# A change to a kernel

A Trainium2 kernel in raw Bass. Each change is traced through the code before it is run; then its result is given, and at the end why.

## The inputs

The reference program's inputs, by name, type and shape:

~~~text
x: float32 [64, 32, 256]
ctx_1024: float32 [64, 257, 256]
mask_Bx1xSxS2_bf0: bool [64, 1, 32, 257]
L0_xattn_q_w: float32 [256, 256]
L0_xattn_q_b: float32 [256]
L0_xattn_k_w: float32 [256, 256]
L0_xattn_k_b: float32 [256]
L0_xattn_v_w: float32 [256, 256]
L0_xattn_v_b: float32 [256]
L0_xattn_o_w: float32 [256, 256]
L0_xattn_o_b: float32 [256]
L0_attn_Wq: float32 [256, 256]
L0_attn_bq: float32 [256]
L0_attn_Wk: float32 [256, 256]
L0_attn_bk: float32 [256]
L0_attn_Wv: float32 [256, 256]
L0_attn_bv: float32 [256]
L0_attn_Wo: float32 [256, 256]
L0_attn_bo: float32 [256]
L0_ffn_weight: float8_e4m3fn [256, 256]
L0_ffn_weight_scale: float32 []
L0_ffn_bias: float32 [256]
L1_xattn_w_q: float32 [256, 256]
L1_xattn_b_q: float32 [256]
L1_xattn_w_k: float32 [256, 256]
L1_xattn_b_k: float32 [256]
L1_xattn_w_v: float32 [256, 256]
L1_xattn_b_v: float32 [256]
L1_xattn_w_o: float32 [256, 256]
L1_xattn_b_o: float32 [256]
L1_attn_gate_w1: float32 [256, 64]
L1_attn_gate_b1: float32 [64]
L1_attn_gate_w2: float32 [64, 32]
L1_attn_gate_b2: float32 [32]
L1_attn_U_w: float32 [256, 32]
L1_attn_V_w: float32 [256, 32]
L1_attn_conv_w: float32 [256, 3]
L1_attn_out_w: float32 [32, 256]
L1_attn_out_b: float32 [256]
L1_ffn_router_w: float32 [256, 8]
L1_ffn_router_b: float32 [8]
L1_ffn_sw1: float32 [256, 512]
L1_ffn_sb1: float32 [512]
L1_ffn_sw2: float32 [512, 256]
L1_ffn_sb2: float32 [256]
L1_ffn_rw1: float32 [8, 256, 512]
L1_ffn_rb1: float32 [8, 512]
L1_ffn_rw2: float32 [8, 512, 256]
L1_ffn_rb2: float32 [8, 256]
~~~

## The kernel

This version passes the check below. Parts that the changes do not touch are left out, as marked.

~~~python
from contextlib import ExitStack
import numpy as np
import concourse.bass as bass
from concourse import mybir
F32 = mybir.dt.float32
F32R = mybir.dt.float32r
BF16 = mybir.dt.bfloat16
I32 = mybir.dt.int32
U8 = mybir.dt.uint8
FP8 = mybir.dt.float8e4
ALU = mybir.AluOpType
ACT = mybir.ActivationFunctionType
AX = mybir.AxisListType
B, S, D = 64, 32, 256
SK = 257
SP = SK + SK % 2
P = 128
NT = B * S // P
BT = P // S
H, DH = 16, 16
G = H // BT
L = BT
LAST = 32 + 2 * G
KC = D // P
U = 4
R, GH = 32, 64
E, HID = 8, 512
EX = E + 1
HM = HID // P
TG = 4
EPS = 1e-5
MASKED = -1e30
CAUSAL = -1e9
def build(nc, a):
    with ExitStack() as ctx:
        def sb(name, shape, dt=F32):
            return ctx.enter_context(nc.sbuf_tensor(name, shape, dt))
        def sem(name):
            return ctx.enter_context(nc.semaphore(name))
        class Scratch(ExitStack):
            def __call__(self, name, shape, dt=F32):
                return self.enter_context(nc.sbuf_tensor(name, shape, dt))
        psum = ctx.enter_context(nc.psum_tensor("psum", [P, 8, 512], F32))
# ... lines 44 to 57 left out
        chain = sem("chain")
        chained = [0]
        passed = {}
        def hold(eng, semaphore, count):
            if eng not in passed:
                passed[eng] = sem(f"passed_{len(passed)}")
            eng.wait_ge(semaphore, count)
            eng.sem_inc(passed[eng], 1)
        def link(dve, ins, n=1):
            ins.then_inc(chain, 1)
            chained[0] += 1
            dve.wait_ge(chain, chained[0])
        layers = ["xattn0", "attn0", "ffn0", "xattn1", "mix1", "moe1"]
        var_ready, sqrt_ready, rstd_ready = sem("var_ready"), sem("sqrt_ready"), sem("rstd_ready")
        def dve_variance(dve):
            mean, var, tmp = ln_mv[:, :, 0], ln_mv[:, :, 1], ln_tmp[:, 0, :]
            link(dve, nc.vector.tensor_tensor(tmp, bn_out[:, :, 1], bn_out[:, :, 4], ALU.subtract))
            link(dve, nc.vector.tensor_tensor(mean, bn_out[:, :, 1], bn_out[:, :, 4], ALU.add))
            link(dve, nc.vector.tensor_scalar(mean, mean, 0.5, None, ALU.mult))
            link(dve, nc.vector.scalar_tensor_tensor(out=tmp, in0=tmp, scalar=0.25, in1=tmp, op0=ALU.mult, op1=ALU.mult))
            link(dve, nc.vector.tensor_tensor(var, bn_out[:, :, 2], bn_out[:, :, 5], ALU.add))
            nc.vector.scalar_tensor_tensor(out=var, in0=var, scalar=1.0 / D, in1=tmp, op0=ALU.mult,
                                           op1=ALU.add).then_inc(var_ready, 1)
        def act_sqrt(act, n):
            nc.scalar.preload_act_table(ACT.Sqrt)
            act.wait_ge(var_ready, layers.index(n) + 1)
            nc.scalar.activation(ln_tmp[:, 0, :], ln_mv[:, :, 1], ACT.Sqrt, bias=eps[:, 0:1]).then_inc(sqrt_ready, 1)
        def dve_rstd(dve, n):
            dve.wait_ge(sqrt_ready, layers.index(n) + 1)
            r, s = ln_rstd[:, :], ln_tmp[:, 1, :]
            link(dve, nc.vector.reciprocal(r, ln_tmp[:, 0, :]))
            link(dve, nc.vector.scalar_tensor_tensor(out=s, in0=ln_mv[:, :, 1], scalar=eps[:, 0:1], in1=r,
                                                     op0=ALU.add, op1=ALU.mult))
            link(dve, nc.vector.tensor_tensor(s, s, r, ALU.mult))
            link(dve, nc.vector.tensor_scalar(s, s, -0.5, 1.5, ALU.mult, ALU.add))
            ins = nc.vector.tensor_tensor(r, r, s, ALU.mult)
            ins.then_inc(rstd_ready, 1)
            dve.wait_ge(rstd_ready, layers.index(n) + 1)
        def dve_normalise(t, out):
            return nc.vector.tensor_scalar(out, x[:, t, :], ln_mv[:, t, 0:1], ln_rstd[:, bass.ds(t, 1)],
                                           ALU.subtract, ALU.mult)
        class Small:
            def __init__(self, name, cross):
                self.name, self.cross = name, cross
# ... lines 102 to 121 left out
        def bank(u, k):
            return psum[:, 2 * u + k, :]
        def steps(eng, step):
            for s in range(U):
                step(lambda d: (s - d, (s - d) % U), lambda d: s - d >= 0)
            with eng.Fori(1, NT // U) as i:
                for u in range(U):
                    step(lambda d: (U * i + u - d, (u - d) % U), lambda d: True)
            for s in range(NT, NT + U):
                step(lambda d: (s - d, (s - d) % U), lambda d: s - d < NT)
        def small_tensor(pe, c):
# ... lines 133 to 139 left out
            def scores(u, r):
                nc.tensor.matmul(bank(u, r)[:, 0:D], ident_b[:], causal_b[:].unsqueeze(1).broadcast_to([P, D // S, S]),
                                 start=True, stop=False, skip_group_check=True)
                for k in range(KC):
                    for b in range(BT):
                        j = k * BT + b
                        mm = nc.tensor.matmul(bank(u, r)[:, j * S:(j + 1) * S], sm_qbd[64 * r:64 * r + 64, u, k, b, :],
                                              sm_kT[64 * r:64 * r + 64, u, k, b * S:(b + 1) * S],
                                              start=False, stop=(j == KC * BT - 1), skip_group_check=True)
                return mm
            def step(n, live):
# ... lines 151 to 166 left out
                if live(1):
                    t, u = n(1)
                    pe.wait_ge(sm["xT_ready"], first + t + 1)
                    if not (isinstance(t, int) and t < U):
                        pe.wait_ge(sm["x_updated"], first + t - U + 1)
                    if c.cross:
# ... lines 173 to 260 left out
        def spread_heads(copy, src, dst):
            for r in range(2):
                for rb in range(2):
                    v = src[64 * rb:64 * rb + 64, 0:D].rearrange("p (bb j r q) -> p r bb j q", bb=BT // 2, j=L // 2, r=2)[:, r]
                    w = dst[64 * r:64 * r + 64].rearrange("p j (bb rb) q -> p rb bb j q", rb=2)[:, rb]
                    ins = copy(w, v)
            return ins
        def small_vector(dve, c):
# ... lines 269 to 273 left out
            def step(n, live):
# ... lines 275 to 289 left out
                if live(1):
# ... lines 291 to 297 left out
                    sn3 = sm_sind[:].rearrange("p s (h d) -> p (s h) d", d=DH)
                    wide = [P, 2 * H, DH]
                    half = [P, 2 * H, DH // 2]
                    nc.vector.tensor_tensor(cs3, qk3, rope_cos[:].unsqueeze(1).broadcast_to(wide), ALU.mult).then_inc(sm["rope_parts"], 1)
                    nc.vector.tensor_tensor(sn3[:, :, 0:8], qk3[:, :, 8:16],
                                            rope_sin[:, 0:8].unsqueeze(1).broadcast_to(half), ALU.mult).then_inc(sm["rope_parts"], 1)
# ... lines 304 to 333 left out
        def spread_queries(eng, dst, src):
            return eng.tensor_tensor(
                dst.rearrange("p b (l q) -> p b l q", l=L),
                src.rearrange("p (b q) -> p b q", b=BT).unsqueeze(2).broadcast_to([P, BT, L, S]),
                head_scale[:].unsqueeze(1).unsqueeze(3).broadcast_to([P, BT, L, S]), ALU.mult)
        def pick_heads(src, rinv, dst):
            for l in range(L):
                q = slice(S * l, S * l + S)
                v = src[q].rearrange("p k (j l d) -> p l (k j) d", l=L, d=DH)[:, l]
                r = rinv[q].unsqueeze(2).broadcast_to([S, rinv.shape[1], DH])
                o = dst[q]
                if len(o.shape) == 4:
                    v, r = (z.rearrange("p (g b) d -> p g b d", g=G) for z in (v, r))
                ins = nc.vector.tensor_tensor(o, v, r, ALU.mult)
            return ins
        def row_stats(dve, t, updated, count, stats):
            hold(dve, updated, count)
            nc.vector.bn_stats(bn_out[:, t, :], x[:, t, :]).then_inc(stats, 1)
        def pool_bias(pool, norm_ready, x_biased, bias_ready, b_o, before=0):
            pool.wait_ge(bias_ready, 1)
            with pool.Fori(0, NT) as t:
                pool.wait_ge(norm_ready, before + t + 1)
                nc.gpsimd.tensor_tensor(x[:, t, :], x[:, t, :], b_o, ALU.add).then_inc(x_biased, 1)
# ... lines 357 to 364 left out
        ROUNDS = NT // U
        def ffn_weights(dve):
            dve.wait_ge(f8["weights_loaded"], 16 * 3)
            link(dve, nc.vector.tensor_copy(f8_int[:], f8_bits[:]))
            link(dve, nc.vector.tensor_scalar(f8_mag[:], f8_int[:], 127, None, ALU.bitwise_and))
            link(dve, nc.vector.tensor_scalar(f8_high[:], f8_mag[:], 120.0, None, ALU.is_ge))
            link(dve, nc.vector.scalar_tensor_tensor(out=f8_byte[:], in0=f8_high[:], scalar=-8.0, in1=f8_int[:],
                                                     op0=ALU.mult, op1=ALU.add))
            nc.vector.scalar_tensor_tensor(out=f8_w[:].rearrange("p k n -> p (k n)"), in0=f8_high[:], scalar=1.0,
                                           in1=f8_byte[:].bitcast(FP8), op0=ALU.add, op1=ALU.mult).then_inc(f8["w_ready"], 1)
# ... lines 375 to 378 left out
            def scales(i):
                for u in range(U):
                    dve.wait_ge(f8["norm_ready"], U * i + u + 1)
                    nc.vector.tensor_reduce(f8_amax[:, u:u + 1], f8_xn[:, i % 2, u, :], AX.X, ALU.max,
                                            apply_absolute_value=True).then_inc(f8["amax_ready"], 1)
                dve.wait_ge(f8["amax_ready"], U * (i + 1))
                nc.vector.tensor_scalar(f8_scale[:], f8_amax[:], 1e-12, 1.0 / 448.0, ALU.max, ALU.mult).then_inc(f8["scale_ready"], 1)
                dve.wait_ge(f8["scale_ready"], i + 1)
                nc.vector.reciprocal(f8_inv[:], f8_scale[:]).then_inc(f8["inv_ready"], 1)
                nc.vector.tensor_scalar(f8_total[:, i % 2, :], f8_scale[:], f8_ws[:, 0:1], None, ALU.mult).then_inc(f8["total_ready"], 1)
            def outputs(i):
                dve.wait_ge(f8["total_ready"], i + 1)
                for u in range(U):
                    t = U * i + u
                    dve.wait_ge(f8["out_done"], t + 1)
                    dve.wait_ge(f8["x_biased"], t + 1)
                    nc.vector.scalar_tensor_tensor(out=x[:, t, :], in0=bank(u, 1)[:, 0:D], scalar=f8_total[:, i % 2, u:u + 1],
                                                   in1=x[:, t, :], op0=ALU.mult, op1=ALU.add).then_inc(f8["x_updated"], 1)
                for u in range(U):
                    row_stats(dve, U * i + u, f8["x_updated"], U * i + u + 1, f8["stats_ready"])
# ... lines 399 to 419 left out
        def ffn_pool(pool):
            pool.wait_ge(f8["w_ready"], 1)
            for i in range(ROUNDS):
                for u in range(U):
                    t = U * i + u
                    pool.wait_ge(f8["norm_ready"], t + 1)
                    nc.gpsimd.tensor_tensor(x[:, t, :], x[:, t, :], f8_bias[:], ALU.add).then_inc(f8["x_biased"], 1)
                for u in range(U):
                    pool.wait_ge(f8["magic_ready"], U * i + u + 1)
                    v = f8_xn[:, i % 2, u, :]
                    nc.gpsimd.tensor_tensor(v, v, f8_magic[:, u, :], ALU.add).then_inc(f8["added"], 1)
# ... lines 431 to 447 left out
            def normalise(i):
                for u in range(U):
                    t = U * i + u
                    nc.scalar.activation(f8_xn[:, i % 2, u, :], x[:, t, :], ACT.Identity, bias=f8_shift[:, t:t + 1],
                                         scale=ln_rstd[:, t:t + 1]).then_inc(f8["norm_ready"], 1)
            def scale(i):
                act.wait_ge(f8["inv_ready"], i + 1)
                for u in range(U):
                    v = f8_xn[:, i % 2, u, :]
                    nc.scalar.activation(v, v, ACT.Identity, scale=f8_inv[:, u:u + 1]).then_inc(f8["scaled"], 1)
# ... lines 458 to 487 left out
        J = BT * G
# ... lines 489 to 523 left out
        def context_high(act, t, par, k):
            act.wait_ge(x1["ctx_loaded"], 16 * (t + 1))
            nc.scalar.activation(x1_cs[par][0][:, k, :], x1_ctx[:, k, :], ACT.Copy).then_inc(x1["ctx_high"], 1)
        def mask(act, t, par):
            act.wait_ge(x1["mask_loaded"], 16 * (t + 1))
            nc.scalar.activation(x1_mask[par][:, :, 0:SK], x1_mask8[:], ACT.Copy).then_inc(x1["mask_ready"], 1)
        def queries_high(act, t):
            nc.scalar.activation(x1_qhigh[:].rearrange("p h g c -> p g h c"),
                                 x1_qT[:, :, bass.ds(t * P, P)].rearrange("p g (h c) -> p g h c", h=2),
                                 ACT.Copy).then_inc(x1["q_high"], 1)
# ... lines 534 to 554 left out
        ORDER = [(0, "k0", 1, 0), (1, "k1", 1, 0), (2, "plT", 1, -1), (3, "v", 1, 0),
# ... lines 556 to 558 left out
        PIECES = len(ORDER)
        LEAD = 13
        HJ = J // 2
        STACK = 2 * 32 + HJ
        def kv_bank(n):
            return psum[:, n % 2, :]
        def place(kind, b=0):
            return next(n for n, (_, k, bb, _) in enumerate(ORDER) if (k, bb) == (kind, b))
        def kv_count(n, t):
            return PIECES // 2 * (t + 1) + n // 2 - (LEAD // 2 - n % 2)
        def kv_free(eng, n, t):
            eng.wait_ge(x1[f"kv{n % 2}_free"], kv_count(n, t))
        def kv_done(eng, n, t):
            eng.wait_ge(x1[f"kv{n % 2}_done"], kv_count(n, t))
        def kv_taken(eng, n, t):
            eng.wait_ge(x1[f"kv{n % 2}_free"], kv_count(n, t) + 1)
        def x1_tiles(eng, tile):
            tile(0, 0, False, True, True)
            with eng.Fori(0, (NT - 2) // 2) as i:
                for n in range(2):
                    tile(2 * i + (1 + n), (1 + n) % 2, True, True, True)
            tile(NT - 1, (NT - 1) % 2, True, True, False)
            tile(NT, NT % 2, True, False, False)
        def exact(out, pairs, first, last, **kw):
            for n, (v, w) in enumerate(pairs):
                mm = nc.tensor.matmul(out, v, w, start=(first and n == 0), stop=(last and n == len(pairs) - 1), **kw)
            return mm
        def parts(v, w):
            return ((v[0], w[0]), (v[0], w[1]), (v[1], w[0]))
        def x1_piece(pe, n, t, par):
            _, kind, b, whose = ORDER[n]
            ct = x1_cs[(par + 1) % 2 if whose == 1 else par]
            out = kv_bank(n)
            if kind == "k0" and b == 0:
                pe.wait_ge(x1["ctx_split"], t + 1 + 1)
            kv_free(pe, n, t)
# ... lines 595 to 598 left out
            elif kind in ("k0", "k1"):
                m = slice(int(kind[1]) * P, int(kind[1]) * P + P)
                for k in range(KC):
                    mm = exact(out[:, 0:SP], parts([w[:, k, m] for w in x1_wks], [c[:, k, b * SP:(b + 1) * SP] for c in ct]),
# ... lines 603 to 621 left out
        def x1_no_piece(pe, n, t):
            kv_free(pe, n, t)
            pe.sem_inc(x1[f"kv{n % 2}_done"], 1)
            pe.sem_inc(x1[f"kv{n % 2}_free"], 1)
        def x1_tensor(pe):
# ... lines 627 to 635 left out
            def last_key(t, h):
                kv_taken(pe, place("plT", h), t)
                nc.tensor.matmul(psum[:, 6 + h, :], x1_plT[:], x1_vlbd[:, h, :, :].rearrange("p j d -> p (j d)"),
                                 start=False, stop=True, skip_group_check=True).then_inc(x1["last_done"], 1)
            def tile(t, par, before, own, after):
                there = {-1: before, 0: own, 1: after}
                for s in range(J):
# ... lines 643 to 666 left out
                    if before if s < 3 else own:
# ... lines 668 to 672 left out
                        for c in range(2):
                            mm = nc.tensor.matmul(psum[:, 6 + b // 2, (b % 2) * D + g * 64:(b % 2) * D + (g + 1) * 64],
                                                  x1_pT[:, j % 2, c, :], x1_v[:, b % 2, c, g * 64:(g + 1) * 64],
                                                  start=(b % 2 == 0 and g == 0 and c == 0), stop=False, skip_group_check=True)
                        mm.then_inc(x1["pv_done"], 1)
                    for n, (at, _, _, whose) in enumerate(ORDER):
                        if at == s:
                            if there[whose]:
                                x1_piece(pe, n, t, par)
                            else:
                                x1_no_piece(pe, n, t)
                    if s == 4 and before:
                        last_key(t, 1)
                    if s == 12 and own:
                        pe.wait_ge(x1["vlbd_ready"], t + 1)
                        last_key(t, 0)
            x1_tiles(pe, tile)
        def x1_scalar(act):
            nc.scalar.preload_act_table(ACT.Exp)
            def take(n, t):
                _, kind, b, _ = ORDER[n]
                if kind in ("k0", "k1"):
                    m = int(kind[1])
                    hold(act, x1[f"kv{n % 2}_done"], kv_count(n, t))
                    for r in range(2):
# ... lines 698 to 705 left out
                elif kind == "vl":
                    if not (isinstance(t, int) and t < 0):
                        act.wait_ge(x1["vlbd_ready"], t + 1)
                    kv_done(act, n, t)
# ... lines 710 to 722 left out
            def tile(t, par, before, own, after):
                there = {-1: before, 0: own, 1: after}
                for s in range(J):
# ... lines 726 to 739 left out
                    for n, (at, _, _, whose) in enumerate(ORDER):
                        if at == s and there[whose]:
                            take(n, t)
            x1_tiles(act, tile)
        def x1_vector(dve):
            dve.wait_ge(x1["x_biased"], NT)
            def take(n, t):
                _, kind, b, whose = ORDER[n]
                freed = x1[f"kv{n % 2}_free"]
                if kind in ("k0", "k1"):
                    m = int(kind[1])
                    dve.wait_ge(x1["k_high"], 2 * BT * (t + whose) + 2 * b + m + 1)
                    for r in range(2):
# ... lines 753 to 776 left out
            def inverse(h, n):
                c = slice(h * HJ, (h + 1) * HJ)
                nc.vector.tensor_scalar(x1_void[:, c], x1_nmax[:, c], 1e10, 0.0, ALU.mult, ALU.mult)
                nc.vector.reciprocal(x1_rinv[:, c], x1_sum[:, c]).then_inc(x1["rinv_ready"], 1)
                dve.wait_ge(x1["rinv_ready"], 2 * n + 1)
                nc.vector.tensor_tensor(x1_rinv[:, c], x1_rinv[:, c], x1_void[:, c], ALU.add).then_inc(x1["rinv_ready"], 1)
            def heads(h, n):
                dve.wait_ge(x1["rinv_ready"], 2 * n + 2)
                dve.wait_ge(x1["last_done"], n + 1)
                c = slice(h * HJ, (h + 1) * HJ)
                pick_heads(psum[:, 6 + h:7 + h, :], x1_rinv[:, c], x1_o[:, c, :]).then_inc(x1["heads_ready"], 1)
            for n in range(LEAD, PIECES):
                if ORDER[n][3] == 1 and ORDER[n][1] != "vl":
                    take(n, -1)
            def tile(t, par, before, own, after):
                there = {-1: before, 0: own, 1: after}
                for s in range(J):
# ... lines 794 to 803 left out
                    for n, (at, _, _, whose) in enumerate(ORDER):
                        if at == s - 1 and there[whose]:
                            take(n, t)
                    if s == 0 and own:
                        take(place("vl"), t - 1)
                    if s == 3 and before:
                        dve.wait_ge(x1["exp_ready"], J * t)
                        inverse(1, 2 * t - 1)
                    if s == 4 and before:
                        heads(1, 2 * t - 1)
                    if s == 11 and own:
                        dve.wait_ge(x1["exp_ready"], J * t + HJ)
                        inverse(0, 2 * t)
                    if s == 12 and own:
                        heads(0, 2 * t)
                    if s == 15 and before:
                        n = place("out")
                        hold(dve, x1[f"kv{n % 2}_free"], kv_count(n, t) + 1)
# ... lines 822 to 825 left out
        def x1_pool_weights(pool):
            pool.wait_ge(x1["weights_loaded"], 16 * 8)
            pool.wait_ge(var_ready, layers.index("xattn1") + 1)
            for v in x1_mask:
                nc.gpsimd.memset(v[:], 0.0).then_inc(x1["zeroed"], 1)
            for v in (x1_plT, x1_vls):
                nc.gpsimd.memset(v[:].bitcast(F32), 0.0).then_inc(x1["zeroed"], 1)
            for w, (high, low) in ((x1_wk, x1_wks), (x1_wv, x1_wvs)):
                nc.gpsimd.tensor_copy(high[:], w[:]).then_inc(x1["w_split"], 1)
                pool.wait_ge(x1["w_split"], 1 if w is x1_wk else 3)
                nc.gpsimd.tensor_tensor(low[:], w[:], high[:].bitcast(F32), ALU.subtract).then_inc(x1["w_split"], 1)
        def x1_context(pool, t, par):
            high, low = x1_cs[par]
            pool.wait_ge(x1["ctx_high"], KC * (t + 1))
            nc.gpsimd.tensor_tensor(low[:], x1_ctx[:], high[:].bitcast(F32), ALU.subtract).then_inc(x1["ctx_split"], 1)
        def x1_pool(pool):
            def queries(t):
                own = x1_qT[:, :, bass.ds(t * P, P)].rearrange("p g (h c) -> p g h c", h=2)
                hold(pool, x1["q_high"], t + 1)
                nc.gpsimd.tensor_tensor(x1_qlow[:].rearrange("p h g c -> p g h c"), own, x1_qhigh[:].rearrange("p h g c -> p g h c").bitcast(F32),
                                        ALU.subtract).then_inc(x1["q_low"], 1)
            def spread(t, h):
                if h == 0:
                    pool.wait_ge(x1["q_low"], t + 1)
                for dst, src in ((x1_qh, x1_qhigh), (x1_ql, x1_qlow)):
                    shape = [P, 2 * G, L, S]
                    ins = nc.gpsimd.tensor_tensor(
                        dst[:, h].rearrange("p g b (l q) -> p (g b) l q", l=L),
                        src[:, h].rearrange("p g (b q) -> p (g b) q", b=2).unsqueeze(2).broadcast_to(shape),
                        head_scale[:].unsqueeze(1).unsqueeze(3).broadcast_to(shape), ALU.mult)
                ins.then_inc(x1["qbd_ready"], 1)
# ... lines 857 to 890 left out
        mx = {s: sem(f"mix1_{s}") for s in (
            "weights_loaded", "taps_ready", "bias_ready", "norm_ready", "xT_done", "xT_ready", "huv_done", "h_ready",
            "gate_done", "gate_ready", "sum_ready", "gu_ready", "glob_ready", "out_done", "x_biased", "x_updated", "stats_ready")}
        def turned(u):
            return psum[:, 5 + 2 * (u // 2), (u % 2) * D:(u % 2 + 1) * D]
        def mix_vector(dve):
# ... lines 897 to 905 left out
            def normalise(i):
                if i > 0:
                    dve.wait_ge(mx["xT_done"], U * i)
                for u in range(U):
                    dve_normalise(U * i + u, sm_xn[:, u, :]).then_inc(mx["norm_ready"], 1)
            normalise(0)
            for i in range(ROUNDS):
# ... lines 913 to 917 left out
                nc.vector.tensor_tensor_scan(mx_sum[on_u, :], mx_keep[on_v, :], psum[on_v, 1, :], 0.0, ALU.mult,
                                             ALU.add).then_inc(mx["sum_ready"], 1)
                dve.wait_ge(mx["gate_ready"], i + 1)
                nc.vector.tensor_tensor(mx_gu[on_u, :], psum[on_u, 1, :], mx_gate[on_u, :], ALU.mult).then_inc(mx["gu_ready"], 1)
                dve.wait_ge(mx["gu_ready"], i + 1)
# ... lines 923 to 931 left out
        def mix_tensor(pe):
            pe.wait_ge(mx["weights_loaded"], 16 * 8)
            def turn(i):
                for u in range(U):
                    pe.wait_ge(mx["norm_ready"], U * i + u + 1)
                    for k in range(KC):
                        mm = nc.tensor.transpose(turned(u)[:, k * P:(k + 1) * P], sm_xn[:, u, k * P:(k + 1) * P], ident[:])
                    mm.then_inc(mx["xT_done"], 1)
            turn(0)
            pe.wait_ge(mx["taps_ready"], 3 * KC + 4)
            for i in range(ROUNDS):
                xT = mx_xT[i % 2]
                pe.wait_ge(mx["xT_ready"], U * (i + 1))
                for k in range(KC):
                    mm = nc.tensor.matmul(psum[:, 1, :], mx_w[:, k, :], xT[:, 1, k, 1:1 + U * P], start=(k == 0), stop=(k == KC - 1))
                mm.then_inc(mx["huv_done"], 1)
                for u in range(U):
                    if i > 0:
                        pe.wait_ge(mx["x_updated"], U * (i - 1) + u + 1)
                    for k in range(KC):
                        for j in range(3):
                            nc.tensor.matmul(bank(u, 0)[:, k * P:(k + 1) * P], xT[:, j, k, u * P + j:(u + 1) * P + j],
                                             mx_taps[:, k, j, :], start=(k == 0 and j == 0), stop=False, skip_group_check=True)
                    if u == 0:
                        pe.wait_ge(mx["h_ready"], i + 1)
                        nc.tensor.matmul(psum[on_u, 3, :], mx_w2[:], mx_h[:], start=True, stop=True).then_inc(mx["gate_done"], 1)
                        if i + 1 < ROUNDS:
                            turn(i + 1)
                pe.wait_ge(mx["glob_ready"], i + 1)
                for u in range(U):
                    nc.tensor.matmul(bank(u, 0)[:, 0:D], mx_glob[on_u, u * P:(u + 1) * P], mx_wo[on_u, :], start=False, stop=True,
                                     skip_group_check=True).then_inc(mx["out_done"], 1)
        def mix_scalar(act):
            act_sqrt(act, "mix1")
            nc.scalar.preload_act_table(ACT.Sigmoid)
            act.wait_ge(mx["taps_ready"], 3 * KC + 4)
            def take(i):
                for u in range(U):
                    act.wait_ge(mx["xT_done"], U * i + (u // 2 + 1) * 2)
                    for j, (s0, s1) in enumerate(((0, S - 1), (0, S), (1, S))):
                        src = turned(u).rearrange("p (k b s) -> p k b s", k=KC, b=BT)
                        dst = mx_xT[i % 2][:, j, :, 1 + u * P:1 + (u + 1) * P].rearrange("p k (b s) -> p k b s", b=BT)
                        ins = nc.scalar.activation(dst[:, :, :, s0:s1], src[:, :, :, s0:s1], ACT.Copy)
                    ins.then_inc(mx["xT_ready"], 1)
            take(0)
            for i in range(ROUNDS):
                act.wait_ge(mx["huv_done"], i + 1)
                nc.scalar.activation(mx_h[:], psum[0:GH, 1, :], ACT.Relu, bias=mx_b1[:, 0:1]).then_inc(mx["h_ready"], 1)
                act.wait_ge(mx["gate_done"], i + 1)
                nc.scalar.activation(mx_gate[on_u, :], psum[on_u, 3, :], ACT.Sigmoid, bias=mx_b2[on_u, 0:1]).then_inc(mx["gate_ready"], 1)
                if i + 1 < ROUNDS:
                    take(i + 1)
        me_raw = sb("me_raw", [P, 2, 1024])
        me_b1 = sb("me_b1", [P, EX, HM])
        me_b2 = sb("me_b2", [EX, D])
        me_rw = sb("me_rw", [P, KC, E])
        me_rb = sb("me_rb", [P, E])
        me_before = sb("me_before", [P, E, E])
        me = {s: sem(f"moe1_{s}") for s in (
            "weights_loaded", "router_split", "norm_ready", "xT_done", "xh_ready", "xl_ready", "lT_done", "lT_ready", "logits_done", "logits_read",
            "exp_ready", "gate_ready", "gT_done", "gT_ready", "raw_loaded", "w1h", "w1_split", "w2_split",
            "up_done", "h_ready", "hh_ready", "hl_ready", "down_done", "acc_ready", "stored")}
        def split(dve, high, low, src, sem_h, count, sem_l):
            nc.vector.tensor_copy(high, src).then_inc(sem_h, 1)
            dve.wait_ge(sem_h, count)
            nc.vector.tensor_tensor(low, src, high.bitcast(F32), ALU.subtract).then_inc(sem_l, 1)
        def moe_weights(dve, e, par):
            dve.wait_ge(me["raw_loaded"], 16 * (e + 1))
            split(dve, me_wh[par][:, 0, :], me_wl[par][:, 0, :], me_raw[:, 0, :], me["w1h"], 2 * e + 1, me["w1_split"])
            split(dve, me_wh[par][:, 1, :], me_wl[par][:, 1, :], me_raw[:, 1, :], me["w1h"], 2 * e + 2, me["w2_split"])
        def moe_prep_vector(dve):
            dve.wait_ge(me["weights_loaded"], 16 * 5)
            link(dve, nc.vector.tensor_copy(me_rwh[:], me_rw[:]))
            link(dve, nc.vector.tensor_tensor(me_rwl[:], me_rw[:], me_rwh[:].bitcast(F32), ALU.subtract))
            nc.vector.memset(me_gate[:], 1.0).then_inc(me["router_split"], 1)
            dve_rstd(dve, "moe1")
            with dve.Fori(0, NT // U) as i:
                for u in range(U):
                    dve_normalise(U * i + u, sm_xn[:, u, :]).then_inc(me["norm_ready"], 1)
                for u in range(U):
                    t = U * i + u
                    dve.wait_ge(me["xh_ready"], t + 1)
                    nc.vector.tensor_tensor(me_xl[:, :, bass.ds(t * P, P)], bank(u, 0)[:, 0:D].rearrange("p (k s) -> p k s", k=KC),
                                            me_xh[:, :, bass.ds(t * P, P)].bitcast(F32), ALU.subtract).then_inc(me["xl_ready"], 1)
        def moe_gates(dve):
            dve.wait_ge(me["logits_done"], 1)
            dve.wait_ge(me["router_split"], 1)
            wide = [P, NT, E]
            link(dve, nc.vector.tensor_tensor(me_pr[:], logits(), me_rb[:].unsqueeze(1).broadcast_to(wide), ALU.add))
            link(dve, nc.vector.tensor_reduce(me_st[:], me_pr[:], AX.X, ALU.max))
            nc.vector.tensor_tensor(me_pr[:], me_pr[:], me_st[:].unsqueeze(2).broadcast_to(wide), ALU.subtract).then_inc(me["logits_read"], 1)
            dve.wait_ge(me["exp_ready"], 1)
            link(dve, nc.vector.tensor_reduce(me_st[:], me_pr[:], AX.X, ALU.add))
            link(dve, nc.vector.reciprocal(me_st[:], me_st[:]))
            link(dve, nc.vector.tensor_tensor(me_pr[:], me_pr[:], me_st[:].unsqueeze(2).broadcast_to(wide), ALU.mult))
            full = [P, NT, E, E]
            mine, other = me_pr[:].unsqueeze(3).broadcast_to(full), me_pr[:].unsqueeze(2).broadcast_to(full)
            link(dve, nc.vector.tensor_tensor(me_cmp[:], other, mine, ALU.is_equal))
            link(dve, nc.vector.tensor_tensor(me_cmp[:], me_cmp[:], me_before[:].unsqueeze(1).broadcast_to(full), ALU.mult))
            link(dve, nc.vector.tensor_tensor(me_cmp2[:], other, mine, ALU.is_gt))
            link(dve, nc.vector.tensor_tensor(me_cmp[:], me_cmp[:], me_cmp2[:], ALU.add))
            link(dve, nc.vector.tensor_reduce(me_rank[:], me_cmp[:], AX.X, ALU.add))
            link(dve, nc.vector.tensor_scalar(me_rank[:], me_rank[:], 2.0, None, ALU.is_lt))
            nc.vector.tensor_tensor(me_gate[:, :, 0:E], me_rank[:], me_pr[:], ALU.mult).then_inc(me["gate_ready"], 1)
        def logits():
            return bank(3, 1)[:, 0:NT * E].rearrange("p (t e) -> p t e", t=NT)
        def moe_prep_tensor(pe):
            pe.wait_ge(me["router_split"], 1)
            with pe.Fori(0, NT // U) as i:
                for u in range(U):
                    pe.wait_ge(me["norm_ready"], U * i + u + 1)
                    for k in range(KC):
                        mm = nc.tensor.transpose(bank(u, 0)[:, k * P:(k + 1) * P], sm_xn[:, u, k * P:(k + 1) * P], ident[:])
                    mm.then_inc(me["xT_done"], 1)
                pe.wait_ge(me["xl_ready"], U * (i + 1))
                pe.wait_ge(me["lT_ready"], 1 + i)
                for k in range(KC):
                    rows = [v[:, k, bass.ds(i * (U * P), U * P)] for v in (me_xh, me_xl)]
                    mm = exact(bank(1, 1)[0:E, :], parts([w[:, k, :] for w in (me_rwh, me_rwl)], rows), k == 0, k == KC - 1)
                mm.then_inc(me["lT_done"], 1)
            pe.wait_ge(me["lT_ready"], 1 + NT // U)
            for t in range(NT):
                mm = nc.tensor.transpose(bank(3, 1)[:, t * E:(t + 1) * E], me_lT[:, t * P:(t + 1) * P], ident[0:E, 0:E])
            mm.then_inc(me["logits_done"], 1)
        def moe_prep_scalar(act):
            act_sqrt(act, "moe1")
            act.wait_ge(me["raw_loaded"], 16)
            for m in range(2):
                nc.scalar.activation(me_wh[0][:, m, :], me_raw[:, m, :], ACT.Copy).then_inc(me["w1h"], 1)
            with act.Fori(0, NT // U) as i:
                for u in range(U):
                    t = U * i + u
                    hold(act, me["xT_done"], t + 1)
                    nc.scalar.activation(me_xh[:, :, bass.ds(t * P, P)], bank(u, 0)[:, 0:D].rearrange("p (k s) -> p k s", k=KC),
                                         ACT.Copy).then_inc(me["xh_ready"], 1)
                hold(act, me["lT_done"], i + 1)
                nc.scalar.activation(me_lT[:, bass.ds(i * (U * P), U * P)], bank(1, 1)[0:E, :], ACT.Copy).then_inc(me["lT_ready"], 1)
            act.wait_ge(me["logits_read"], 1)
            nc.scalar.activation(me_pr[:], me_pr[:], ACT.Exp).then_inc(me["exp_ready"], 1)
        NG = NT // TG
        def down_psum(gr, tau):
            return psum[:, 4 + 2 * (gr % 2) + tau // 2, (tau % 2) * D:(tau % 2) * D + D]
        def moe_experts(eng, expert):
            expert(0, 0)
            gates_turned(eng)
            with eng.Fori(0, (EX - 3) // 2) as i:
                for n in range(2):
                    expert(2 * i + (1 + n), (1 + n) % 2)
            expert(EX - 2, (EX - 2) % 2)
            expert(EX - 1, (EX - 1) % 2)
        def gates_turned(eng):
            for i in range(NT // U):
                if eng is nc.tensor:
                    if i == 0:
                        eng.wait_ge(me["h_ready"], HM * NG)
                        eng.wait_ge(me["gate_ready"], 1)
                    for u in range(U):
                        mm = nc.tensor.transpose(psum[0:EX, i, u * P:(u + 1) * P], me_gate[:, U * i + u, :], ident[:])
                    mm.then_inc(me["gT_done"], 1)
                elif eng is nc.scalar:
                    eng.wait_ge(me["gT_done"], i + 1)
                    nc.scalar.copy(me_gT[:, i * U * P:(i + 1) * U * P], psum[0:EX, i, :]).then_inc(me["gT_ready"], 1)
        def moe_tensor(pe):
            pairs = lambda vh, vl, wh, wl: ((vh, wh), (vh, wl), (vl, wh))
            def expert(e, par):
                wh, wl = me_wh[par], me_wl[par]
                last = isinstance(e, int) and e == EX - 1
                if not isinstance(e, int):
                    pe.wait_ge(me["gT_ready"], NT // U)
                pe.wait_ge(me["w1_split"], e + 1)
                for gr in range(NG):
                    done = NG * e + gr
                    toks = slice(gr * 512, (gr + 1) * 512)
                    for m in range(HM):
                        n = 0
                        for k in range(KC):
                            cols = slice(k * 512 + m * P, k * 512 + (m + 1) * P)
                            for w, v in pairs(wh[:, 0, cols], wl[:, 0, cols], me_xh[:, k, toks], me_xl[:, k, toks]):
                                mm = nc.tensor.matmul(psum[:, m, :], w, v, start=(n == 0), stop=(n == 5))
                                n += 1
                        mm.then_inc(me["up_done"], 1)
                    if gr == 0:
                        pe.wait_ge(me["w2_split"], 1 + e + 1)
                    if not isinstance(e, int) or done >= 2:
                        pe.wait_ge(me["acc_ready"], TG * (done - 1))
                    for m in range(HM):
                        pe.wait_ge(me["hl_ready"], HM * done + m + 1)
                        w2 = slice(m * D, (m + 1) * D)
                        for tau in range(TG):
                            rows = slice(tau * P, (tau + 1) * P)
                            if last and m == 0:
                                t = TG * gr + tau
                                nc.tensor.matmul(down_psum(gr, tau), me_gT[:, t * P:(t + 1) * P], me_b2[:], start=(tau % 2 == 0),
                                                 stop=False, skip_group_check=True)
                            for n, (v, w) in enumerate(pairs(me_hh[:, m, rows], me_hl[:, m, rows], wh[:, 1, w2], wl[:, 1, w2])):
                                mm = nc.tensor.matmul(down_psum(gr, tau), v, w, start=(not last and m == 0 and n == 0 and tau % 2 == 0),
                                                      stop=(m == HM - 1 and n == 2), skip_group_check=True)
                    mm.then_inc(me["down_done"], 1)
            moe_experts(pe, expert)
        def moe_scalar(act):
            nc.scalar.preload_act_table(ACT.Gelu)
            def expert(e, par):
                for gr in range(NG):
                    for m in range(HM):
                        n = HM * (NG * e + gr) + m + 1
                        hold(act, me["up_done"], 1 + n)
                        bias = me_b1[:, e, m:m + 1] if isinstance(e, int) else me_b1[:, bass.ds(e, 1), m:m + 1].rearrange("p e m -> p (e m)")
                        nc.scalar.activation(me_h[:, m, :], psum[:, m, :], ACT.Gelu, bias=bias).then_inc(me["h_ready"], 1)
            moe_experts(act, expert)
        def moe_vector(dve):
            def expert(e, par):
                for gr in range(NG):
                    for m in range(HM):
                        n = HM * (NG * e + gr) + m + 1
                        dve.wait_ge(me["h_ready"], n)
                        split(dve, me_hh[:, m, :], me_hl[:, m, :], me_h[:, m, :], me["hh_ready"], n, me["hl_ready"])
                    dve.wait_ge(me["down_done"], 1 + NG * e + gr + 1)
                    for tau in range(TG):
                        t = TG * gr + tau
                        nc.vector.scalar_tensor_tensor(out=x[:, t, :], in0=down_psum(gr, tau), scalar=me_gate[:, t, bass.ds(e, 1)],
                                                       in1=x[:, t, :], op0=ALU.mult, op1=ALU.add).then_inc(me["acc_ready"], 1)
                    if gr == 1 and not (isinstance(e, int) and e == EX - 1):
                        moe_weights(dve, e + 1, 1 - par)
            moe_gates(dve)
            moe_experts(dve, expert)
        with Scratch() as scratch:
            for c in smalls:
                c.w_qkv = scratch(f"{c.name}_w_qkv", [P, KC, 3 * D])
                c.w_o = scratch(f"{c.name}_w_o", [P, KC, D])
                c.b_qk = scratch(f"{c.name}_b_qk", [P, 2 * D])
                c.b_v = scratch(f"{c.name}_b_v", [P, KC, P])
                c.b_o = scratch(f"{c.name}_b_o", [P, D])
            sm_xT = scratch("sm_xT", [P, U, KC, P])
            sm_cT = scratch("sm_cT", [P, U, KC, P])
            sm_qk = scratch("sm_qk", [P, U, 2, D])
            sm_cosd = scratch("sm_cosd", [P, 2, D])
            sm_sind = scratch("sm_sind", [P, 2, D])
            sm_vbd = scratch("sm_vbd", [P, U, G, BT, 64])
            sm_qbd = scratch("sm_qbd", [P, U, KC, BT, P])
            sm_kT = scratch("sm_kT", [P, U, KC, P])
            sm_p = scratch("sm_p", [P, U, BT * G, S])
            sm_max = scratch("sm_max", [P, U, BT * G])
            sm_sum = scratch("sm_sum", [P, U, BT * G])
            sm_rinv = scratch("sm_rinv", [P, U, BT * G])
            sm_pT = scratch("sm_pT", [P, U, G, P])
            sm_o = scratch("sm_o", [P, U, BT * G, DH])
            sm_oT = scratch("sm_oT", [P, U, KC, BT, S])
            f8_xn = scratch("f8_xn", [P, 2, U, D])
            f8_magic = scratch("f8_magic", [P, U, D])
            f8_q = scratch("f8_q", [P, U, D], BF16)
            f8_qT = scratch("f8_qT", [P, U, KC, P], BF16)
            f8_amax = scratch("f8_amax", [P, U])
            f8_scale = scratch("f8_scale", [P, U])
            f8_inv = scratch("f8_inv", [P, U])
            f8_total = scratch("f8_total", [P, 2, U])
            f8_shift = scratch("f8_shift", [P, NT])
            f8_int = scratch("f8_int", [P, KC * D], I32)
            f8_mag = scratch("f8_mag", [P, KC * D], I32)
            f8_high = scratch("f8_high", [P, KC * D])
            f8_byte = scratch("f8_byte", [P, KC * D], U8)
        with Scratch() as scratch:
            x1_xT = scratch("x1_xT", [P, KC, U * P])
            x1_qT = scratch("x1_qT", [P, G, NT * P])
            x1_mask = [scratch(f"x1_mask{n}", [S, BT, SP], BF16) for n in range(2)]
            x1_wks = [scratch(f"x1_wk{n}", [P, KC, D], F32R) for n in ("h", "l")]
            x1_wvs = [scratch(f"x1_wv{n}", [P, KC, D], F32R) for n in ("h", "l")]
            x1_cs = [[scratch(f"x1_ctx{par}{n}", [P, KC, BT * SP + LAST], F32R) for n in ("h", "l")] for par in range(2)]
            x1_qhigh = scratch("x1_qhigh", [P, 2, G, 2 * S], F32R)
            x1_qlow = scratch("x1_qlow", [P, 2, G, 2 * S], F32R)
            x1_qh = scratch("x1_qh", [P, 2, G, 2, P], F32R)
            x1_ql = scratch("x1_ql", [P, 2, G, 2, P], F32R)
            x1_k = scratch("x1_k", [P, 2, G, SP], F32R)
            x1_v = scratch("x1_v", [P, 2, 2, D])
            x1_vls = scratch("x1_vls", [STACK, 2 * D], F32R)
            x1_vlbd = scratch("x1_vlbd", [STACK, 2, HJ, 64], F32R)
            x1_p = scratch("x1_p", [P, BT * G, SK])
            x1_nmax = scratch("x1_nmax", [P, BT * G])
            x1_sum = scratch("x1_sum", [P, BT * G])
            x1_rinv = scratch("x1_rinv", [P, BT * G])
            x1_void = scratch("x1_void", [P, BT * G])
            x1_pT = scratch("x1_pT", [P, 2, 2, P])
            x1_plT = scratch("x1_plT", [STACK, P], F32R)
            x1_o = scratch("x1_o", [P, BT * G, DH])
            x1_oT = scratch("x1_oT", [P, KC, BT, S])
        with Scratch() as scratch:
            mx_taps = scratch("mx_taps", [P, KC, 3, P])
            mx_xT = [scratch(f"mx_xT{n}", [P, 3, KC, U * P + 2]) for n in range(2)]
            mx_h = scratch("mx_h", [GH, U * P])
            mx_gate = scratch("mx_gate", [GH + R, U * P])
            mx_sum = scratch("mx_sum", [GH + R, U * P])
            mx_gu = scratch("mx_gu", [GH + R, U * P])
            mx_glob = scratch("mx_glob", [GH + R, U * P])
        with Scratch() as scratch:
            me_xh = scratch("me_xh", [P, KC, NT * P], F32R)
            me_xl = scratch("me_xl", [P, KC, NT * P], F32R)
            me_wh = [scratch(f"me_wh{n}", [P, 2, 1024], F32R) for n in range(2)]
            me_wl = [scratch(f"me_wl{n}", [P, 2, 1024], F32R) for n in range(2)]
            me_h = scratch("me_h", [P, HM, 512])
            me_hh = scratch("me_hh", [P, HM, 512], F32R)
            me_hl = scratch("me_hl", [P, HM, 512], F32R)
            me_rwh = scratch("me_rwh", [P, KC, E], F32R)
            me_rwl = scratch("me_rwl", [P, KC, E], F32R)
            me_lT = scratch("me_lT", [E, NT * P])
            me_pr = scratch("me_pr", [P, NT, E])
            me_st = scratch("me_st", [P, NT])
            me_cmp = scratch("me_cmp", [P, NT, E, E])
            me_cmp2 = scratch("me_cmp2", [P, NT, E, E])
# ... lines 1239 to 1243 left out
        def _(sp):
# ... lines 1245 to 1278 left out
            with sp.Fori(0, EX) as e:
                hold(sp, me["w2_split"], 1 + e)
                sp.dma_start(me_raw[:], a["moe1_w"][e]).then_inc(me["raw_loaded"], 16)
            for gr in range(NG):
                sp.wait_ge(me["acc_ready"], TG * (NG * (EX - 1) + gr + 1))
                sp.dma_start(out_tiles[:, TG * gr:TG * (gr + 1), :], x[:, TG * gr:TG * (gr + 1), :]).then_inc(me["stored"], 16)
            sp.wait_ge(me["stored"], 16 * NG)
        @block.tensor
# ... lines 1287 to 1300 left out
        def _(act):
            act.wait_ge(consts_loaded, 16 * 8)
            small_scalar(act, small["xattn0"])
            small_scalar(act, small["attn0"])
            ffn_scalar(act)
            x1q_scalar(act)
            x1_scalar(act)
            mix_scalar(act)
            moe_prep_scalar(act)
            moe_scalar(act)
# ... lines 1311 to 1355 left out
def layout(inputs):
    f = {k: np.asarray(v) for k, v in inputs.items()}
    out = {}
    rows = lambda w: np.ascontiguousarray(w.reshape(KC, P, -1).transpose(1, 0, 2))
    wide = lambda v: np.ascontiguousarray(np.broadcast_to(v.reshape(1, -1), (P, v.size)))
    heads = lambda w, order=range(G): np.ascontiguousarray(
        w.reshape(G, 2, 2, DH, -1)[list(order)].transpose(2, 0, 3, 1, 4).reshape(P, KC, -1))
# ... lines 1363 to 1373 left out
    for name, q, k, v, o, perm in (
# ... lines 1375 to 1383 left out
        out[f"{name}_w_o"] = heads(w[3], parity)
        out[f"{name}_b_qk"] = wide(np.concatenate([b[0][perm], b[1][perm]]))
        out[f"{name}_b_v"] = np.ascontiguousarray(np.broadcast_to(heads(b[2], parity), (P, KC, P)))
        out[f"{name}_b_o"] = wide(b[3])
    out["ffn0_w"] = rows(f["L0_ffn_weight"].view(np.uint8).T).reshape(P, KC * D)
    out["ffn0_ws"] = np.ascontiguousarray(np.broadcast_to(f["L0_ffn_weight_scale"].reshape(1, 1), (P, 1)))
    out["ffn0_bias"] = wide(f["L0_ffn_bias"])
    for n in "qkv":
        out[f"xattn1_w{n}"] = rows(f[f"L1_xattn_w_{n}"].T)
# ... lines 1393 to 1395 left out
    out["xattn1_bv"] = np.ascontiguousarray(np.broadcast_to(heads(f["L1_xattn_b_v"]), (P, KC, P)))
    out["xattn1_bo"] = wide(f["L1_xattn_b_o"])
    out["mix1_w"] = rows(np.concatenate([f["L1_attn_gate_w1"], f["L1_attn_U_w"], f["L1_attn_V_w"]], axis=1))
    out["mix1_b1"] = f["L1_attn_gate_b1"].reshape(GH, 1)
# ... lines 1400 to 1402 left out
    out["mix1_wo"] = f["L1_attn_out_w"]
    out["mix1_bo"] = wide(f["L1_attn_out_b"])
    w1 = np.concatenate([f["L1_ffn_rw1"], f["L1_ffn_sw1"][None]])
    w2 = np.concatenate([f["L1_ffn_rw2"], f["L1_ffn_sw2"][None]])
# ... lines 1407 to 1412 left out
    out["moe1_rw"] = rows(f["L1_ffn_router_w"])
    out["moe1_rb"] = wide(f["L1_ffn_router_b"])
    p = np.arange(P)
    out["ident"] = np.eye(P, dtype=np.float32)
# ... lines 1417 to 1432 left out
def kernel(**inputs):
    import concourse.bacc as bacc
    from concourse.bass_utils import run_bass_kernel_spmd
    arrays = layout(inputs)
    nc = bacc.Bacc("TRN2", target_bir_lowering=False, num_devices=1)
    args = {}
    for name, v in arrays.items():
        args[name] = nc.dram_tensor(f"in_{name}", v.shape, mybir.dt.from_np(v.dtype), kind="ExternalInput").ap()
    args["out"] = nc.dram_tensor("out_x", (B * S, D), F32, kind="ExternalOutput").ap()
    build(nc, args)
    r = run_bass_kernel_spmd(nc, [{f"in_{k}": v for k, v in arrays.items()}], core_ids=[0])
    return r.results[0]["out_x"].reshape(B, S, D)
~~~

## The check

Each version is built for the chip and then run in the instruction-level simulator with its race detector on. The run must end, and the outputs must be finite and agree with the reference within bounds. A version can fail by a data race, a semaphore race, a deadlock, NaN or inf, wrong values, a read of memory that it has not written, or a refusal by the build. The simulator fills memory that was never written with NaN and refuses most reads of bytes that still belong to an earlier tile.

## Change 1, to the kernel above

~~~diff
--- before.py
+++ after.py
@@ -1020,6 +1020,8 @@
             link(dve, nc.vector.tensor_tensor(me_pr[:], logits(), me_rb[:].unsqueeze(1).broadcast_to(wide), ALU.add))
             link(dve, nc.vector.tensor_reduce(me_st[:], me_pr[:], AX.X, ALU.max))
             nc.vector.tensor_tensor(me_pr[:], me_pr[:], me_st[:].unsqueeze(2).broadcast_to(wide), ALU.subtract).then_inc(me["logits_read"], 1)
+        def moe_gates_end(dve):
+            wide = [P, NT, E]
             dve.wait_ge(me["exp_ready"], 1)
             link(dve, nc.vector.tensor_reduce(me_st[:], me_pr[:], AX.X, ALU.add))
             link(dve, nc.vector.reciprocal(me_st[:], me_st[:]))
@@ -1145,6 +1147,9 @@
                         n = HM * (NG * e + gr) + m + 1
                         dve.wait_ge(me["h_ready"], n)
                         split(dve, me_hh[:, m, :], me_hl[:, m, :], me_h[:, m, :], me["hh_ready"], n, me["hl_ready"])
+                    if isinstance(e, int) and (e, gr) == (0, 0):
+                        moe_gates_end(dve)
+                        dve.wait_ge(me["gate_ready"], 1)
                     dve.wait_ge(me["down_done"], 1 + NG * e + gr + 1)
                     for tau in range(TG):
                         t = TG * gr + tau
~~~

### Trace

1. Hunk 1 cuts `moe_gates` after the subtract that increments `logits_read`. The rest, from `dve.wait_ge(me["exp_ready"], 1)` to the multiply that increments `gate_ready`, becomes `moe_gates_end`, with its own `wide`. It touches `me_pr`, `me_st`, `me_cmp`, `me_cmp2`, `me_before`, `me_rank`, `me_gate`, `chain`, `exp_ready` and `gate_ready`. Hunk 2 calls it in the VectorE `expert`, after the four splits and before the `down_done` wait, when e is the int 0 and gr is 0, and adds a wait on `gate_ready` >= 1.

2. Names and call count. `full`, `mine` and `other` are assigned inside the moved part; `wide` is reassigned there; `me_before` and `link` come from `build`. `moe_experts` calls `expert(0, 0)` once with an int; the loop passes `2 * i + ...` with a loop variable, and the tail passes 7 and 8. The guard is therefore met once, outside any `Fori`, so each `link` gets one count.

3. `chain` counts. `link` takes the next count in emission order and VectorE waits for it at once. The two links left in `moe_gates` come first, then those of the moved part. `split` uses `hh_ready`, not `chain`, so the counts still rise in program order.

4. Can the move close a cycle? NG = 16 / 4 = 4 and HM = 4. VectorE in gr 0 first waits `h_ready` 1 to 4. ACT produces these after `moe_prep_scalar`, whose last lines wait `logits_read` >= 1 and run the Exp. `logits_read` is still incremented in `moe_gates`, before the experts, so ACT is released. Gelu then needs `up_done`, which PE gives after `w1_split` >= 1; no printed PE line before that needs `gate_ready`.

5. Does PE need the gates earlier than they now come? Its only printed `gate_ready` wait is in `gates_turned`, after all of expert 0. Within expert 0, PE waits for `acc_ready` from done = 2 on: 4 at done 2, 8 at done 3. For done 0 and 1 it needs only `hl_ready` and the weights. The first four splits supply `hl_ready` 1 to 4 before the moved part starts, so PE can run gr 0's down products and gr 1's up products meanwhile. VectorE needs only `exp_ready`, already incremented ahead of the Gelus. It then waits `down_done` >= 2, counting a seed not visible here that the old code needed too. No cycle appears.

6. `me_pr` and `me_st`. Subtract writes `me_pr`; ACT waits `logits_read`, rewrites it, and increments `exp_ready`; the moved reduce waits for that. The reduce overwrites `me_st`, which the subtract read; the subtract's completion is behind `exp_ready`. Both are ordered.

7. What did the old `exp_ready` wait also order for the splits? They write `me_hh` and `me_hl`, whose bytes may be shared with earlier scratch groups. Each split now waits `h_ready`, on a Gelu that follows the Exp in ACT's queue, which the Trainium skill describes as strict FIFO. Those ACT dependencies are thus still behind the split.

8. PSUM. `logits()` is `bank(3, 1)`, bank 7, which `down_psum(1, tau)` also uses for tau 2 and 3. Only the add in `moe_gates` reads it, and its `link` completes before any split. PE reaches gr 1's down products only after `hl_ready` 5, so bank 7 is free. The moved instructions touch no PSUM, hence add no collision with PE on banks 0 to 6.

9. Are the scratch gate buffers still intact later? `me_cmp`, `me_cmp2`, `me_pr` and `me_st` share one `Scratch` with `me_h`, `me_hh` and `me_wh`, hence have separate bytes. The declarations of `me_rank`, `me_gate` and `me_gT` are left out. The printed `expert` lines write neither `me_pr` nor `me_cmp`.

10. Readers of `me_gate`. The accumulate's scalar `me_gate[:, t, bass.ds(e, 1)]` first comes in gr 0, after the new wait on `gate_ready`. The Trainium skill warns that a scalar operand just written by VectorE can be read stale without a semaphore; this wait supplies it. PE's transposes wait `gate_ready` too, and column E is set by the memset behind `router_split`. `gate_ready` is incremented once, so two waiters at 1 are unambiguous.

11. Other places. `moe_weights` at gr 1 comes after the moved part and keeps its waits. The pool, SP and seed lines are partly left out; nothing printed there waits on `gate_ready`.

12. No fault was found. The riskiest new access is gr 0's scalar read of `me_gate` soon after its late write, closed by `dve.wait_ge(me["gate_ready"], 1)`. The likeliest remaining risk is an unseen waiter on `gate_ready`. The forecast is a pass.

Verdict before the run: it passes the check (chance of passing: 91 in 100).

### Result

The version passed the check.

## Why change 1 passed

A near version failed with a data race:

~~~text
RaceCondition: Single-core race (core 0)
READ(me_gate) without proper synchronization with prior op WRITE(me_gate) which is DVE instruction #2077, but this READ is only synchronized with DVE instructions through #2076.
Prior Instruction I-8759 : DVE TensorTensor wait:S[chain]>=71 out=[dt.float32@me_gate_set:[[144, 128], [9, 16], [1, 8]]] in=[dt.float32@me_rank_set:[[128, 128], [1, 128]], dt.float32@me_pr_set:[[128, 128], [1, 128]]] op=AluOpType.mult  update:S[moe1_gate_ready]++1
[cut]
~~~

From that version to this one:

~~~diff
--- before.py
+++ after.py
@@ -1150,4 +1150,5 @@
                     if isinstance(e, int) and (e, gr) == (0, 0):
                         moe_gates_end(dve)
+                        dve.wait_ge(me["gate_ready"], 1)
                     dve.wait_ge(me["down_done"], 1 + NG * e + gr + 1)
                     for tau in range(TG):
~~~

The place most likely to break is expert 0, group 0. There the accumulate takes `scalar=me_gate[:, t, bass.ds(e, 1)]`, and the last instruction of `moe_gates_end` now writes `me_gate` just before it, with only `.then_inc(me["gate_ready"], 1)` and no `link`. The line that holds is `dve.wait_ge(me["gate_ready"], 1)`.

The near version lacks exactly that line. Its message names the write, DVE #2077, the `mult` that updates `moe1_gate_ready`. The `me_gate` read is synchronized only through #2076; the write's own wait, `S[chain]>=71`, covers what precedes it. The message cuts off before naming the reader, but the one line that cures the race is a VectorE wait, and the accumulate's scalar operand is the only printed VectorE read of `me_gate`; PE's transposes already wait for `gate_ready`. The `down_done` wait cannot help, because PE reaches expert 0's products without `gate_ready`.

In the kernel before the change the splits stood between the write and the read. Their `hh_ready` waits on later VectorE instructions carried the order; the move took the write past them.

The deciding rule comes from the message and the Trainium skill: program order on VectorE does not make a read after a write safe. The skill reports stale per-partition scalar operands on trn2 with no semaphore. No run shows whether the near version reads stale values on a chip (not run).

The trace in hindsight. The forecast was right. Step 10 decided it: it named the `me_gate` scalar read, the need for a semaphore on the same engine, and the new wait, which the near run confirms. Steps 4 and 5 recount correctly: NG = 16 / 4 = 4, `acc_ready` 4 at done 2 and 8 at done 3, `down_done` 1 + 0 + 0 + 1 = 2; the pass settles that no cycle arises. Step 8's bank 7 recounts as 2 * 3 + 1, and `hl_ready` as 4 + 0 + 1 = 5. Step 5's seed of `down_done`, step 9's declarations and steps 11 and 12's doubt over other waiters rested on left-out lines; the simulator pass settles them for the checker only.

To carry over. When a VectorE write is moved later, past other VectorE instructions whose waits used to stand between it and a VectorE reader, check that a wait on the write or on a later VectorE compute instruction, or an explicit drain, still stands between the write and the first read, above all for a per-partition scalar operand.
